# A change to a kernel

A Trainium2 kernel in raw Bass. Each change is traced through the code before it is run; then its result is given, and at the end why.

## The inputs

From the reference program:

~~~python
kernel_name = 'mk_hybrid_d1_jaxref_r4_d6ac92'
~~~

The reference program's inputs, by name, type and shape:

~~~text
L0_attn_a_x: float32 [8, 512, 256]
L0_attn_a_qk_w: float32 [256, 512]
L0_attn_a_qk_b: float32 [512]
L0_attn_a_lepe_w: float32 [3, 256, 256]
L0_attn_a_lepe_b: float32 [256]
L0_attn_b_ln1_w: float32 [256]
L0_attn_b_ln1_b: float32 [256]
L0_attn_b_ln2_w: float32 [256]
L0_attn_b_ln2_b: float32 [256]
L0_attn_b_time_decay: float32 [256]
L0_attn_b_time_first: float32 [256]
L0_attn_b_time_mix_k: float32 [1, 1, 256]
L0_attn_b_time_mix_v: float32 [1, 1, 256]
L0_attn_b_time_mix_r: float32 [1, 1, 256]
L0_attn_b_w_key: float32 [256, 256]
L0_attn_b_w_value: float32 [256, 256]
L0_attn_b_w_recept: float32 [256, 256]
L0_attn_b_w_output: float32 [256, 256]
L0_attn_b_f_time_mix_k: float32 [1, 1, 256]
L0_attn_b_f_time_mix_r: float32 [1, 1, 256]
L0_attn_b_f_w_key: float32 [256, 1024]
L0_attn_b_f_w_recept: float32 [256, 256]
L0_attn_b_f_w_value: float32 [1024, 256]
L0_ffn_gate_w: float32 [8, 256]
L0_ffn_w1: float32 [8, 256, 512]
L0_ffn_w2: float32 [8, 512, 256]
L0_ffn_w3: float32 [8, 256, 512]
~~~

## The kernel

This version passes the check below. Parts that the changes do not touch are left out, as marked.

~~~python
import concourse.bass as bass
from concourse import mybir
from contextlib import ExitStack
from dataclasses import dataclass
F32 = mybir.dt.float32
F32R = mybir.dt.float32r
I32 = mybir.dt.int32
U32 = mybir.dt.uint32
ALU = mybir.AluOpType
ACT = mybir.ActivationFunctionType
AXX = mybir.AxisListType.X
P = 128
B, N, C = 8, 512, 256
TB = N // P
T = B * TB
KC = C // P
HEADS, HD = 8, C // 8
LT = 3
EX, H = 8, 512
HC = H // P
TOPK = 2
NBLK = TOPK * B * N // P + EX - 1
ROWS = T * P + P
RW = C + EX
# ... lines 25 to 30 stand in the diff
EPS_INIT = -1e30
@dataclass
class Constants:
    ident: object
    head_mask: object
    block_mask: object
    neg_half: object
# ... lines 38 to 42 left out
    blocks: object
# ... lines 44 to 61 left out
def wait_apart(engine, sem, value, passed):
    wait_count(engine, sem, value)
    engine.sem_inc(passed, 1)
class OwnSteps:
    def __init__(self, engine, sem, per_round):
        self.engine, self.sem, self.per_round = engine, sem, per_round
        self.base, self.k = 0, 0
    def round(self, r):
        assert self.k in (0, self.per_round), (self.k, self.per_round)
        self.base, self.k = r * self.per_round, 0
    def link(self, ins, passed=None):
        self.k += 1
        ins.then_inc(self.sem, 1)
        self.engine.wait_ge(self.sem, self.base + self.k)
        if passed is not None:
            self.engine.sem_inc(passed, 1)
    def pad(self):
        while self.k < self.per_round:
            self.k += 1
            self.engine.sem_inc(self.sem, 1)
def sequence_tiles(x, b):
    return x[:, bass.ds(b * TB, TB)] if not isinstance(b, int) else x[:, b * TB:(b + 1) * TB]
# ... lines 84 to 89 left out
        last = nc.vector.max(tp[:, j, :], lg[:, j, :])
    own.link(last, passed["dve"])
    for j in range(TB):
        last = nc.vector.max_index(ti[:, j, :], tp[:, j, :], lg[:, j, :])
# ... lines 94 to 100 left out
        last = nc.scalar.activation(ex[:, j, :], lg[:, j, :], ACT.Exp, bias=top[:, j:j + 1], accum_out=total[:, j:j + 1])
# ... lines 102 to 104 left out
        last = nc.scalar.activation(xg[:, j, C:RW], ex[:, j, :], ACT.Copy, scale=total[:, j:j + 1])
# ... lines 106 to 110 left out
def token_rows(table, b):
    first = b * TB * P
    rows = table[first:first + TB * P, :] if isinstance(b, int) else table[bass.ds(first, TB * P), :]
    return rows.rearrange("(t p) c -> p t c", p=P)
def stage_constants(nc, const, tables, vectors, gate, vectors_s, gate_s):
    ident, head_mask, block_mask, neg_half = const.ident, const.head_mask, const.block_mask, const.neg_half
    with ExitStack() as ctx:
        made = ctx.enter_context(nc.semaphore("const_made"))
# ... lines 119 to 121 left out
        cleared = ctx.enter_context(nc.semaphore("const_cleared"))
        written = ctx.enter_context(nc.semaphore("const_written"))
        loaded = ctx.enter_context(nc.semaphore("const_loaded"))
        block = ctx.enter_context(nc.Block())
        @block.gpsimd
        def _(pool):
            nc.gpsimd.memset(neg_half[:], -0.5).then_inc(made, 1)
            nc.gpsimd.memset(ident[:], 0.0).then_inc(made, 1)
            nc.gpsimd.memset(head_mask[:], 1.0 / N).then_inc(made, 1)
            nc.gpsimd.memset(block_mask[:], 1.0 / float(N) ** 0.5).then_inc(made, 1)
            nc.gpsimd.memset(ones_f[:], 1.0).then_inc(made, 1)
            nc.gpsimd.memset(before_f[:], 1.0).then_inc(made, 1)
            nc.gpsimd.memset(const.keep[:], 1.0).then_inc(made, 1)
            pool.wait_ge(made, 7)
            nc.gpsimd.affine_select(out=ident[:], in_=ident[:], compare_op=ALU.not_equal, fill=1.0, base=0,
                                    pattern=[[-1, P]], channel_multiplier=1).then_inc(made, 1)
            pair = HD // 2
            nc.gpsimd.affine_select(out=head_mask[:], in_=head_mask[:], compare_op=ALU.is_ge, fill=0.0, base=0,
                                    pattern=[[-pair, HEADS]], channel_multiplier=1).then_inc(made, 1)
            bm = block_mask[:].rearrange("p (g e) -> p g e", e=HD)
            nc.gpsimd.affine_select(out=bm, in_=bm, compare_op=ALU.is_ge, fill=0.0, base=0,
                                    pattern=[[-HD, P // HD], [0, HD]], channel_multiplier=1).then_inc(made, 1)
            nc.gpsimd.affine_select(out=before_f[:], in_=before_f[:], compare_op=ALU.is_ge, fill=0.0, base=-1,
                                    pattern=[[1, P]], channel_multiplier=-1).then_inc(made, 1)
            nc.gpsimd.memset(const.keep[:].rearrange("p (e t) -> p e t", t=T)[:, :, 0:1], 0.0).then_inc(made, 1)
            pool.wait_ge(made, 12)
            nc.gpsimd.affine_select(out=head_mask[:], in_=head_mask[:], compare_op=ALU.is_ge, fill=0.0,
                                    base=pair - 1, pattern=[[pair, HEADS]], channel_multiplier=-1).then_inc(made, 1)
            nc.gpsimd.affine_select(out=bm, in_=bm, compare_op=ALU.is_ge, fill=0.0, base=HD - 1,
                                    pattern=[[HD, P // HD], [0, HD]], channel_multiplier=-1).then_inc(made, 1)
            nc.gpsimd.iota(const.expert_id[:], pattern=[[1, EX], [0, T]], base=0, channel_multiplier=0,
                           allow_small_or_imprecise_dtypes=True).then_inc(made, 1)
            nc.gpsimd.iota(const.lane[:], pattern=[[1, P]], base=0, channel_multiplier=0,
                           allow_small_or_imprecise_dtypes=True).then_inc(made, 1)
            nc.gpsimd.iota(const.blocks[:], pattern=[[1, BW]], base=0, channel_multiplier=0,
                           allow_small_or_imprecise_dtypes=True).then_inc(made, 1)
            nc.gpsimd.iota(const.lane_of[:], pattern=[[0, 1]], base=0, channel_multiplier=1,
                           allow_small_or_imprecise_dtypes=True).then_inc(made, 1)
            nc.gpsimd.iota(const.token[:], pattern=[[P, T]], base=-T * P, channel_multiplier=1,
                           allow_small_or_imprecise_dtypes=True).then_inc(made, 1)
# ... lines 162 to 169 left out
        def _(sp):
            sp.dma_start(vectors_s[:], vectors).then_inc(loaded, 16)
            sp.dma_start(gate_s[:], gate).then_inc(loaded, 16)
            sp.wait_ge(cleared, 1)
            for table, width in tables:
                sp.dma_start(table[T * P:ROWS, :], zeros[:, 0:width]).then_inc(written, 16)
            sp.wait_ge(written, 16 * len(tables))
            sp.wait_ge(loaded, 32)
def phase_attention(nc, x_dram, qk_w, qk_b, lepe_w, lepe_b, gate_s, cos_t, sin_t,
# ... lines 179 to 184 left out
    with ExitStack() as ctx:
        def sb(name, shape, dt=F32):
            return ctx.enter_context(nc.sbuf_tensor(name, shape, dt))
        def sem(name):
            sems.append(nc.alloc_semaphore(name))
            return sems[-1]
# ... lines 191 to 230 left out
        x0_in, x_in, w_in, tab_in = sem("a_x0_in"), sem("a_x_in"), sem("a_w_in"), sem("a_tab_in")
        own_dve, own_pool = sem("a_own_dve"), sem("a_own_pool")
# ... lines 233 to 257 left out
        def _(sp):
# ... lines 259 to 265 left out
            sp.dma_start(x[:, 2 * TB:, :], xv[:, 2 * TB:, :]).then_inc(x_in, 16)
# ... lines 267 to 270 left out
            def load_piece(b, n):
                wait_count(sp, w_stored[n], 32 * b)
                w, width = ((w1, H), (w3, H), (w2, C))[n]
                sp.dma_start(wraw[n][:].rearrange("p (k n) -> p k n", n=width), matrix(w, b)).then_inc(wraw_in[n], 16)
# ... lines 275 to 279 left out
            def store_x(b):
                sp.wait_ge(x1_ready, 2 * b + 2)
                sp.dma_start(token_rows(x_dram_out, b), sequence_tiles(x, b)).then_inc(x_stored, 16)
            def store_rows(b):
                sp.wait_ge(row_ready, b + 1)
                sp.dma_start(token_rows(normed_dram, b), xg[:]).then_inc(rows_stored, 16)
# ... lines 286 to 379 left out
        def _(pool):
            own = OwnSteps(pool, own_pool, 6)
            def rstd(mvt, shifts, done):
# ... lines 383 to 385 left out
                nc.gpsimd.tensor_tensor(shifts[:], mvt[:, :, 0], mvt[:, :, 1], ALU.mult).then_inc(done, 1)
# ... lines 387 to 398 left out
            def period(b, par):
                own.round(b + 1)
                if not is_first(b):
                    wait_apart(pool, var2_ready, b, passed["pool"])
# ... lines 403 to 409 left out
                if not is_last(b):
                    wait_apart(pool, xn_ready, b + 2, passed["pool"])
                    add_bias(b + 1)
                if has_second(b):
                    wait_apart(pool, var_ready, b + 3, passed["pool"])
                    rstd(mv, shift, rstd_ready)
                for h in range(2):
                    wait_apart(pool, v_ready, 2 * b + h + 1, passed["pool"])
# ... lines 418 to 425 left out
        def _(dve):
# ... lines 427 to 463 left out
            nc.vector.tensor_tensor(lepe_lo[:], lepe_raw[:], lepe_hi[:].bitcast(F32), ALU.subtract).then_inc(lepe_ready, 1)
# ... lines 465 to 468 left out
            def weight_low(b, n):
                dve.wait_ge(whi_ready, 3 * b + n + 1)
                nc.vector.tensor_tensor(wlo[n][:], wraw[n][:], whi[n][:].bitcast(F32), ALU.subtract).then_inc(wlo_ready, 1)
            def softmax_begin(b):
                wait_apart(dve, t_emptied, round_gate(b) + 2, passed["dve"])
# ... lines 474 to 477 left out
            def period(b, par):
# ... lines 479 to 506 left out
                if has_second(b):
                    dve.wait_ge(x_in, 16)
                    wait_apart(dve, xn_ready, b + 2, passed["dve"])
# ... lines 510 to 514 left out
                nc.vector.tensor_tensor(kvb[:], q0[:, 0:C].rearrange("p (k e) -> p k e", k=KC),
                                        block_mask[:].unsqueeze(1).to_broadcast([P, KC, P]), ALU.mult).then_inc(kvb_ready, 1)
# ... lines 517 to 540 left out
        def _(pe):
# ... lines 542 to 547 left out
            def gate_transposes(b):
                pe.wait_ge(xg_ready, b)
                transposes(xg, round_gate(b))
            def gate_products(b):
                pe.wait_ge(t_emptied, round_gate(b) + 1)
                for j in range(TB):
                    for k in range(KC):
                        last = nc.tensor.matmul(tb0[:, j * EX:(j + 1) * EX], xgT[:, k, j * P:(j + 1) * P], gate_s[:, k, :],
                                                start=(k == 0), stop=(k == KC - 1))
                last.then_inc(t_filled, 1)
# ... lines 558 to 621 left out
            gate_transposes(B)
            gate_products(B)
    nc.clear_and_free_semaphores(sems)
    nc.all_engine_barrier()
def over_blocks(engine, body):
    assert NBLK % 4 == 3
    for i in range(7):
        body(i, i % 4)
    with engine.Fori(7, NBLK - 7, 4) as i:
        for n in range(4):
# ... lines 632 to 638 stand in the diff
    GROUPS = T // CH
    CELLS = EX * T
    with ExitStack() as ctx:
        def sb(name, shape, dt=F32):
            return ctx.enter_context(nc.sbuf_tensor(tag + name, shape, dt))
        def sem(name):
            return ctx.enter_context(nc.semaphore(tag + name))
# ... lines 646 to 652 stand in the diff
        earlier, rank, place = (sb(n, [P, EX, T]) for n in ("earlier", "rank", "place"))
        chosen = sb("chosen", [P, TOPK, EX, T])
        counti = sb("counti", [P, EX], I32)
        used, endb, base = (sb(n, [P, EX]) for n in ("used", "endb", "base"))
# ... lines 657 to 667 stand in the diff
        spare = sb("spare", [P, BW])
        xs = [sb(f"xs{i}", [P, RW]) for i in range(NX)]
        score = [sb(f"score{i}", [P, 1]) for i in range(2)]
        scored = sb("scored", [P, EX])
        xT_hi, xT_lo = ([sb(f"xT_{part}{i}", [P, KC * P], F32R) for i in range(2)] for part in ("hi", "lo"))
        g = [sb(f"g{i}", [P, H]) for i in range(2)]
        h = [sb(f"h{i}", [P, H]) for i in range(2)]
        hT_hi, hT_lo = ([sb(f"hT_{part}{i}", [P, HC, P], F32R) for i in range(2)] for part in ("hi", "lo"))
        homes = [chosen[:].rearrange("p k e t -> p (k e t)")] + [t[:].rearrange("p k j b -> p (k j b)") for t in block_hot]
        y = [t[:, 0:C] for t in homes]
        gather_token = [sb(f"gather_token{i}", [P, 1], U32) for i in range(NX)]
        add_token = [sb(f"add_token{i}", [P, 1], U32) for i in range(NX)]
# ... lines 680 to 688 stand in the diff
        loaded = [sem(f"loaded{i}") for i in range(NX)]
        added = sem("added")
        xT_hi_ready, xT_ready, xt_done = sem("xT_hi_ready"), sem("xT_ready"), sem("xt_done")
        a_done, b_done, th_done, y_done = sem("a_done"), sem("b_done"), sem("th_done"), sem("y_done")
        silu_done, h_ready, hT_hi_ready, hT_ready, y_evac = (sem("silu_done"), sem("h_ready"), sem("hT_hi_ready"),
                                                             sem("hT_ready"), sem("y_evac"))
        block = ctx.enter_context(nc.Block())
        def column(t, i):
            return t[:, bass.ds(i, 1)] if not isinstance(i, int) else t[:, i:i + 1]
        def downs(i):
            return i + 1
# ... lines 700 to 752 stand in the diff
                else:
                    pool.wait_ge(row_used, i - NX + 1)
                pool.sem_inc(passed["pool"], 1)
                nc.gpsimd.indirect_dma_start(xs[q][:], None, normed_dram[:],
                                             bass.IndirectOffsetOnAxis(ap=gather_token[q][:], axis=0)
                                             ).then_inc(loaded[q], 16)
            def add(i, q):
                wait_apart(pool, y_evac, i + 1, passed["pool"])
                if not is_first(i):
                    wait_apart(pool, added, 16 * i, passed["pool"])
                nc.gpsimd.indirect_dma_start(x_dram[:], bass.IndirectOffsetOnAxis(ap=add_token[q][:], axis=0),
                                             y[q], None, compute_op=ALU.add).then_inc(added, 16)
# ... lines 765 to 775 left out
            pool.wait_ge(added, 16 * NBLK)
        @block.scalar
        def _(act):
# ... lines 779 to 787 left out
            def evacuate_h(i, par):
                act.wait_ge(th_done, i + 1)
                wait_count(act, y_done, downs(i - 1))
                nc.scalar.activation(hT_hi[par][:].rearrange("p k t -> p (k t)"), th_bank[par][:], ACT.Copy).then_inc(hT_hi_ready, 1)
            def evacuate_y(i, q):
                act.wait_ge(y_done, downs(i + 1))
                if not (isinstance(i, int) and i < NX):
                    act.wait_ge(added, 16 * (i - NX + 1))
# ... lines 796 to 801 left out
            act.wait_ge(table_ready, 1)
# ... lines 803 to 815 left out
            evacuate_y(NBLK - 2, (NBLK - 2) % NX)
            evacuate_h(NBLK - 1, 0)
            evacuate_y(NBLK - 1, (NBLK - 1) % NX)
        @block.vector
        def _(dve):
            own = OwnSteps(dve, own_dve, 0)
            nc.vector.memset(earlier[:, 0:1, 0:1], 0.0)
            own.link(nc.vector.tensor_tensor(hot[:], idx[:].unsqueeze(2).to_broadcast([P, TOPK, EX, T]),
                                             const.expert_id[:].unsqueeze(1).to_broadcast([P, TOPK, EX, T]), ALU.is_equal))
            nc.vector.tensor_tensor(both[:], hot[:, 0, :, :].bitcast(F32), hot[:, 1, :, :].bitcast(F32), ALU.add).then_inc(both_ready, 1)
            dve.wait_ge(count_done, 1)
            cells = earlier[:].rearrange("p e t -> p (e t)")
            own.link(nc.vector.tensor_tensor_scan(cells[:, 1:CELLS], all_count[:, 0:CELLS - 1], const.keep[:, 1:CELLS], 0.0,
                                                  ALU.add, ALU.mult))
            own.link(nc.vector.scalar_tensor_tensor(out=counti[:], in0=all_count[:, T - 1:CELLS:T], scalar=float(P - 1),
# ... lines 831 to 838 stand in the diff
                                                    in1=rank[:], op0=ALU.mult, op1=ALU.add))
            own.link(nc.vector.tensor_tensor(chosen[:], hot[:].bitcast(F32), place[:].unsqueeze(1).to_broadcast([P, TOPK, EX, T]),
                                             ALU.mult))
            own.link(nc.vector.tensor_reduce(posf[:], chosen[:].rearrange("p k e t -> p k t e"), AXX, ALU.add))
            own.link(nc.vector.tensor_copy(posi[:], posf[:]))
            nc.vector.tensor_scalar(lane_at[:], posi[:], P - 1, None, ALU.bitwise_and)
            own.link(nc.vector.tensor_scalar(block_at[:], posi[:], 7, None, ALU.arith_shift_right))
            for n in range(GROUPS):
# ... lines 847 to 849 left out
                nc.vector.tensor_tensor(block_hot[n % DEPTH][:], block_at[:, :, tiles].unsqueeze(3).to_broadcast([P, TOPK, CH, BW]),
                                        const.blocks[:].unsqueeze(1).unsqueeze(1).to_broadcast([P, TOPK, CH, BW]),
                                        ALU.is_equal).then_inc(block_hot_ready, 1)
                nc.vector.tensor_tensor(row_hot[n % DEPTH][:], lane_at[:, :, tiles].unsqueeze(3).to_broadcast([P, TOPK, CH, P]),
                                        const.lane[:].unsqueeze(1).unsqueeze(1).to_broadcast([P, TOPK, CH, P]),
                                        ALU.is_equal).then_inc(row_hot_ready, 1)
            by_block = [P, BW, EX]
            nc.vector.tensor_tensor(begun[:], const.blocks[:].unsqueeze(2).to_broadcast(by_block),
                                    base[:].unsqueeze(1).to_broadcast(by_block), ALU.is_ge)
            dve.wait_ge(sent_used, GROUPS)
            own.link(nc.vector.tensor_scalar(spare[:], token_count[:, 0:BW], 0.0, const.lane_of[:, 0:1], ALU.is_equal, ALU.mult))
            own.link(nc.vector.scalar_tensor_tensor(out=row_token[:], in0=token_count[:, 0:BW], scalar=float(T * P),
# ... lines 862 to 880 stand in the diff
                nc.vector.tensor_copy(xT_hi[par][:], xt_bank[:, 0:C]).then_inc(xT_hi_ready, 1)
                dve.wait_ge(xT_hi_ready, i + 1)
                nc.vector.tensor_tensor(xT_lo[par][:], xt_bank[:, 0:C], xT_hi[par][:].bitcast(F32), ALU.subtract).then_inc(xT_ready, 1)
            def row_scores(i, q):
                hot_here = expert_hot[:, i, :] if isinstance(i, int) else expert_hot[:, bass.ds(i, 1), :].rearrange("p a e -> p (a e)")
                last = nc.vector.scalar_tensor_tensor(out=scored[:], in0=xs[q][:, C:RW], scalar=1.0, in1=hot_here,
                                                      op0=ALU.mult, op1=ALU.mult, accum_out=score[q % 2][:])
                if not (isinstance(i, int) and i >= NBLK - NX):
                    last = nc.vector.tensor_copy(gather_token[q][:], column(row_token, i + NX))
                last.then_inc(row_used, 1)
            def low_h(i, par):
                dve.wait_ge(hT_hi_ready, i + 1)
                nc.vector.tensor_tensor(hT_lo[par][:].rearrange("p k t -> p (k t)"), th_bank[par][:],
                                        hT_hi[par][:].rearrange("p k t -> p (k t)").bitcast(F32), ALU.subtract).then_inc(hT_ready, 1)
            evacuate_x(0, 0)
            row_scores(0, 0)
            def step(i, q):
# ... lines 898 to 906 left out
                nc.vector.scalar_tensor_tensor(out=h[par][:], in0=g[par][:], scalar=score[par][:, 0:1], in1=b_bank[par][:],
                                               op0=ALU.mult, op1=ALU.mult).then_inc(h_ready, 1)
# ... lines 909 to 911 left out
        def _(pe):
            pe.sem_inc(y_done, 1)
# ... lines 914 to 916 left out
            nc.tensor.matmul(all_count[:, 0:CELLS], const.ones[:], m, start=True, stop=True).then_inc(count_done, 1)
# ... lines 918 to 925 left out
            def transpose_x(i, q):
# ... lines 927 to 930 left out
                last.then_inc(xt_done, 1)
# ... lines 932 to 949 left out
            def down(i, par, slot):
# ... lines 951 to 960 left out
                last.then_inc(y_done, 1)
            pe.wait_ge(table_ready, 1)
            pe.reg_load(slot_reg[0], slot_at[0:1, 0:1])
            transpose_x(0, 0)
            def step(i, q):
# ... lines 966 to 973 left out
                if not (isinstance(i, int) and i == NBLK - 1):
                    pe.reg_load(next_reg, column(slot_at, i + 1))
                wait_count(pe, h_ready, i - 1)
                up(1, slot, par, b_bank[par], b_done)
                if not (isinstance(i, int) and i == NBLK - 1):
                    transpose_x(i + 1, (q + 1) % NX)
                if not is_first(i):
                    down(i - 1, 1 - par, slot_of(1 - par))
                if not (isinstance(i, int) and i == NBLK - 1):
                    pe.reg_mov(slot_reg[1 - par], next_reg)
            over_blocks(pe, step)
# ... lines 985 to 991 stand in the diff
        def sb(name, shape, dt=F32):
            return ctx.enter_context(nc.sbuf_tensor("b_" + name, shape, dt))
        def sem(name):
            return ctx.enter_context(nc.semaphore("b_" + name))
        wk_s, wv_s, wr_s, wo_s, wf_s = (sb(f"w{n}", [P, KC, C]) for n in "kvrof")
        fv_s = sb("fv", [P, FCH, C])
# ... lines 998 to 1015 left out
        xfk_hi, xfk_lo = sb("xfk_hi", [P, KC, N], F32R), sb("xfk_lo", [P, KC, N], F32R)
        hT, fs = sb("hT", [P, FCH, N]), sb("fs", [P, 2, N])
        fk_raw = hT[:, 0:KC * F // N, :].rearrange("p (k a) n -> p k (a n)", k=KC)
        xgT = sb("xgT", [P, KC, N])
# ... lines 1020 to 1026 stand in the diff
        own_f, own_m, own_m2, own_e, own_r, own_w, own_g, own_s = (sem("own_" + n) for n in ("f", "m", "m2", "e", "r", "w", "g", "s"))
        own_n, own_2, own_c = sem("own_n"), sem("own_2"), sem("own_c")
        a_ready, xb_added = sem("a_ready"), sem("xb_added")
        fk_hi_ready, fk_lo_ready, halved = sem("fk_hi_ready"), sem("fk_lo_ready"), sem("halved")
        xfk_hi_ready, xfk_lo_ready = sem("xfk_hi_ready"), sem("xfk_lo_ready")
# ... lines 1032 to 1036 left out
        num_ready, g_ready = sem("num_ready"), sem("g_ready")
        wo_done, xb_ready, xn2_ready, mix2_ready = sem("wo_done"), sem("xb_ready"), sem("xn2_ready"), sem("mix2_ready")
        fk_done, h_relu, h_ready, fr_done = sem("fk_done"), sem("h_relu"), sem("h_ready"), sem("fr_done")
        fs_ready, vk_done, sum_ready, x3_ready, xg_ready = (sem("fs_ready"), sem("vk_done"), sem("sum_ready"), sem("x3_ready"),
                                                            sem("xg_ready"))
        block = ctx.enter_context(nc.Block())
        def static(b, value):
            return isinstance(b, int) and b == value
        def round_xn(b):
            return b if isinstance(b, int) and b < 2 else 3 if static(b, 2) else 4 * b - 7
        def round_xn2(b):
            return 2 if static(b, 0) else 4 * b - 1 if static(b, B - 1) else 4 * b
        def round_gate(b):
            return 4 * b + 2 if static(b, B - 1) else 4 * b + 4 if static(b, B - 2) else 4 * b + 5 if static(b, B - 3) else 4 * b + 6
        def has_next(b, n):
            return not (isinstance(b, int) and b + n >= B)
        def has_before(b, n):
            return not (isinstance(b, int) and b < n)
        def over_periods(engine, body):
            body(0)
            body(1)
            with engine.Fori(2, B - 2) as b:
                body(b)
            body(B - 2)
# ... lines 1061 to 1078 stand in the diff
            def store_x(b):
                sp.wait_ge(x3_ready, 2 * b + 2)
                sp.dma_start(token_rows(x_to, b), sequence_tiles(x, b)).then_inc(x_stored, 16)
            def period(b):
                if has_before(b, 2):
                    store_rows(b - 2)
                if has_before(b, 1):
# ... lines 1086 to 1091 left out
        def _(act):
            def normalise(dst, src, scale, bias, done):
                for j in range(TB):
                    last = nc.scalar.activation(dst[:, j, 0:C], src(j), ACT.Identity, bias=bias(j), scale=scale(j))
                last.then_inc(done, 1)
            def norm(b):
                act.wait_ge(rstd_ready, b + 1)
                act.sem_inc(passed["act"], 1)
                normalise(xn, lambda j: tile_of(x, b, j), lambda j: tile_of(scales, b, j)[:, 1:2],
                          lambda j: tile_of(shifts, b, j)[:, 1:2], xn_ready)
            def carry(b):
                wait_count(act, xb_added, b)
                act.wait_ge(rstd_ready, b + 1)
                act.sem_inc(passed["act"], 1)
# ... lines 1106 to 1110 left out
            def route_norm(b):
                act.wait_ge(rstdg_ready, b + 1)
                wait_count(act, rows_stored, 16 * b)
                act.sem_inc(passed["act"], 1)
# ... lines 1115 to 1127 left out
            def evacuate(b, n, dst, src):
                act.wait_ge(kvr_done, 6 * b + n + 1)
                f, scale = (ACT.Tanh, 0.5) if dst is sg else (ACT.Copy, 1.0)
                nc.scalar.activation(dst[:, n % 2, :], xb_[src][:], f, scale=scale).then_inc(kvr_evac, 1)
# ... lines 1132 to 1158 left out
            def hidden(b):
                wait_count(act, vk_done, 2 * b)
                for m in range(FCH):
                    act.wait_ge(fk_done, FCH * b + m + 1)
                    nc.scalar.activation(hT[:, m, :], xb_[m % 4][:], ACT.Relu).then_inc(h_relu, 1)
                    act.wait_ge(h_relu, FCH * b + m + 1)
                    nc.scalar.activation(hT[:, m, :], hT[:, m, :], ACT.Square).then_inc(h_ready, 1)
            def receptance(b):
                wait_count(act, x3_ready, 2 * b)
                for h in range(2):
                    act.wait_ge(fr_done, 2 * b + h + 1)
                    nc.scalar.activation(fs[:, h, :], xb_[4 + h][:], ACT.Tanh, scale=0.5).then_inc(fs_ready, 1)
# ... lines 1171 to 1185 left out
            nc.scalar.activation(decay[:], vec["time_decay"], ACT.Exp).then_inc(prep, 1)
# ... lines 1187 to 1201 left out
            nc.scalar.activation(fv_s[:], fv_s[:], ACT.Copy, scale=0.5).then_inc(halved, 1)
# ... lines 1203 to 1244 left out
        def _(pool):
            def rstd(mvt, shiftt, own, ready, done, b):
                wait_apart(pool, ready, b + 1, passed["pool"])
# ... lines 1248 to 1250 left out
                nc.gpsimd.tensor_tensor(mvt[:, :, 1], mvt[:, :, 1], neg_half[:, 0:TB], ALU.pow).then_inc(own, 1)
                pool.wait_ge(own, 2 * b + 2)
                nc.gpsimd.tensor_tensor(shiftt[:], mvt[:, :, 0], mvt[:, :, 1], ALU.mult).then_inc(done, 1)
            def rstd_in(b):
                wait_apart(pool, var_ready, b + 1, passed["pool"])
# ... lines 1256 to 1258 left out
                nc.gpsimd.tensor_scalar(mv[:, :, 0], mv[:, :, 0], -1.0, None, ALU.mult).then_inc(own_n, 1)
                wait_apart(pool, own_n, 2 * b + 1, passed["pool"])
                nc.gpsimd.tensor_tensor(here, both[:], neg_half[:].rearrange("p (t s) -> p t s", s=2), ALU.pow).then_inc(own_n, 1)
                wait_apart(pool, own_n, 2 * b + 2, passed["pool"])
                nc.gpsimd.tensor_tensor(there, here, mv[:, :, 0:1].to_broadcast([P, TB, 2]), ALU.mult).then_inc(rstd_ready, 1)
            def add_mixed(b):
                wait_apart(pool, xb_ready, 2 * b + 2, passed["pool"])
                xt = sequence_tiles(x, b)
                nc.gpsimd.tensor_tensor(xt, xt, xb[:], ALU.add).then_inc(xb_added, 1)
            def add_channel(b, h):
                wait_apart(pool, xb_added, b + 1, passed["pool"])
                wait_apart(pool, sum_ready, 2 * b + h + 1, passed["pool"])
                first = b * TB + 2 * h
                xt = x[:, first:first + 2, :] if isinstance(b, int) else x[:, bass.ds(first, 2), :]
                nc.gpsimd.tensor_tensor(xt, xt, fs[:, h, :].rearrange("p (t c) -> p t c", c=C), ALU.add).then_inc(x3_ready, 1)
            rstd_in(0)
# ... lines 1275 to 1280 stand in the diff
                if has_next(b, 2):
                    rstd_in(b + 2)
                if has_before(b, 1):
                    add_channel(b - 1, 1)
                    rstd(mvg, shiftg, own_c, varg_ready, rstdg_ready, b - 1)
                if has_next(b, 1):
                    wait_apart(pool, num_ready, b + 2, passed["pool"])
# ... lines 1288 to 1293 left out
        def _(dve):
            f, m_, m2, e_, r_, w_, g_, s_ = (OwnSteps(dve, sm, n) for sm, n in (
# ... lines 1296 to 1322 left out
            def low_key(b):
                dve.wait_ge(xfk_hi_ready, b + 1)
                nc.vector.tensor_tensor(xfk_lo[:], xfk[:], xfk_hi[:].bitcast(F32), ALU.subtract).then_inc(xfk_lo_ready, 1)
# ... lines 1326 to 1357 left out
            def quotient(b):
                dve.wait_ge(kvr_evac, 6 * b + 6)
                r_.link(nc.vector.scalar_tensor_tensor(out=num[:], in0=sg[:], scalar=1.0, in1=num[:], op0=ALU.add, op1=ALU.mult))
                dve.sem_inc(num_ready, 1)
                r_.link(nc.vector.reciprocal(den[:], den[:]))
                nc.vector.tensor_tensor(gT[:], num[:], den[:], ALU.mult).then_inc(g_ready, 1)
            def time_output(b):
                w_.round(b)
                dve.wait_ge(a_ready, b + 1)
                for h in range(2):
                    dve.wait_ge(wo_done, 2 * b + h + 1)
                    t = xb[:, 2 * h:2 * h + 2, :].rearrange("p t c -> p (t c)")
                    nc.vector.tensor_tensor(t, t, xb_[h][:], ALU.add).then_inc(xb_ready, 1)
# ... lines 1371 to 1376 left out
            def softmax_begin(b):
                s_.round(b)
                wait_apart(dve, t_emptied, round_gate(b) + 2, passed["dve"])
# ... lines 1380 to 1383 left out
            def finish(b, h):
                dve.wait_ge(fs_ready, 2 * b + h + 1)
                dve.wait_ge(vk_done, 2 * b + h + 1)
                nc.vector.scalar_tensor_tensor(out=fs[:, h, :], in0=fs[:, h, :], scalar=1.0, in1=xb_[2 + h][:],
                                               op0=ALU.add, op1=ALU.mult).then_inc(sum_ready, 1)
# ... lines 1389 to 1393 left out
            dve.wait_ge(x_in[0], 16)
            begin(0)
            dve.wait_ge(prep, 2)
            nc.vector.tensor_scalar(ndecay[:], decay[:], -1.0, None, ALU.mult).then_inc(prep, 1)
            dve.wait_ge(prep, 3)
            dve.wait_ge(x_in[1], 16)
# ... lines 1400 to 1408 left out
            dve.wait_ge(x_in[2], 16 * (B - 2))
# ... lines 1410 to 1443 left out
        def _(pe):
# ... lines 1445 to 1450 left out
            def token_product(out, src, w, chunks):
                for j in range(2):
                    for i in range(chunks):
                        last = nc.tensor.matmul(out[:, j * C:(j + 1) * C], src(i, j), w[:, i, :],
                                                start=(i == 0), stop=(i == chunks - 1))
                return last
            def cut(src, h):
                return lambda i, j: src[:, i, (2 * h + j) * P:(2 * h + j + 1) * P]
# ... lines 1459 to 1468 left out
            def project_v(b):
                wait_count(pe, sum_ready, 2 * b - 3)
                wait_count(pe, h_relu, FCH * (b - 1))
# ... lines 1472 to 1475 left out
            def time_product(b):
                pe.wait_ge(g_ready, b + 1)
                wait_count(pe, h_relu, FCH * b)
                if static(b, 0):
                    pe.wait_ge(kvr_evac, 6)
                    pe.wait_ge(halved, 1)
                for h in range(2):
                    token_product(xb_[h], cut(gT, h), wo_s, KC).then_inc(wo_done, 1)
            def gate_products(b):
                pe.wait_ge(t_emptied, round_gate(b) + 1)
                for j in range(TB):
                    for i in range(KC):
                        last = nc.tensor.matmul(tbk[0][:, j * EX:(j + 1) * EX], xgT[:, i, j * P:(j + 1) * P], gate_s[:, i, :],
                                                start=(i == 0), stop=(i == KC - 1))
                last.then_inc(t_filled, 1)
# ... lines 1491 to 1503 stand in the diff
                    pe.wait_ge(kvr_evac, 6 * b + 12)
                else:
                    pe.wait_ge(xb_ready, 2 * b + 2)
                if static(b, 0):
                    pe.wait_ge(fk_lo_ready, 1)
                def key_product(m, w, src, start, stop):
                    for i in range(KC):
                        last = nc.tensor.matmul(xb_[m % 4][:], w[:, i, m * P:(m + 1) * P], src[:, i, :],
# ... lines 1512 to 1521 left out
                for m in range(FCH):
                    if m >= 4:
                        pe.wait_ge(h_relu, FCH * b + m - 3)
# ... lines 1525 to 1537 left out
            def period(b):
# ... lines 1539 to 1544 left out
                if has_before(b, 1):
                    value_product(b - 1, 1)
                key_products(b)
                if has_next(b, 2):
# ... lines 1549 to 1552 left out
                if has_next(b, 1):
                    pe.wait_ge(kvr_evac, 6 * b + 8)
                for h in range(2):
                    token_product(xb_[4 + h], cut(xfr, h), wf_s, KC).then_inc(fr_done, 1)
                if static(b, 0):
                    pe.wait_ge(halved, 2)
# ... lines 1559 to 1569 stand in the diff
            gate_products(B - 1)
VECTORS = ("ln1_w", "ln1_b", "ln2_w", "ln2_b", "time_decay", "time_first", "time_mix_k", "time_mix_v", "time_mix_r",
           "f_time_mix_k", "f_time_mix_r")
def build(nc, x_in, qk_w, qk_b, lepe_w, lepe_b, w_key, w_value, w_recept, w_output, f_w_key, f_w_recept, f_w_value,
          w1, w2, w3, gate, vectors, cos_t, sin_t, out):
    x_mid = nc.dram_tensor("x_rows", (ROWS, C), F32, kind="Internal").ap()
    normed = nc.dram_tensor("normed_rows", (ROWS, RW), F32, kind="Internal").ap()
    w_split = nc.dram_tensor("split_weights", (EX, P, 6, PIECE), F32R, kind="Internal").ap()
    with ExitStack() as ctx:
        def sb(name, shape, dt=F32):
            return ctx.enter_context(nc.sbuf_tensor(name, shape, dt))
        idx = sb("chosen_expert", [P, TOPK, T])
        x, xg = sb("x", [P, T, C]), sb("xg", [P, TB, RW])
        const = Constants(
            ident=sb("ident", [P, P]), head_mask=sb("head_mask", [P, HEADS]), block_mask=sb("block_mask", [P, P]),
            neg_half=sb("neg_half", [P, 2 * TB]), keep=sb("keep", [P, EX * T]), ones=sb("ones", [P, P], F32R),
            before=sb("before", [P, P], F32R), expert_id=sb("expert_id", [P, EX, T]), lane=sb("lane", [P, P]),
            blocks=sb("blocks", [P, BW]), lane_of=sb("lane_of", [P, 1]), token=sb("token", [P, T]))
        gate_s = sb("gate", [P, KC, EX])
        vectors_s = sb("vectors", [P, len(VECTORS), KC])
        vec = {name: vectors_s[:, n, :] for n, name in enumerate(VECTORS)}
        bank = [ctx.enter_context(nc.psum_tensor(f"bank{i}", [P, N], F32)) for i in range(8)]
        passed = {engine: ctx.enter_context(nc.semaphore("passed_" + engine)) for engine in ("dve", "pool", "act")}
        stored = [[ctx.enter_context(nc.semaphore(f"{what}_stored{i}")) for what in ("x", "rows")] for i in range(2)]
# ... lines 1594 to 1601 stand in the diff
        "L0_attn_b_w_key", "L0_attn_b_w_value", "L0_attn_b_w_recept", "L0_attn_b_w_output", "L0_attn_b_f_w_key",
        "L0_attn_b_f_w_recept", "L0_attn_b_f_w_value", "L0_ffn_w1", "L0_ffn_w2", "L0_ffn_w3"]
def kernel(**inputs):
    import numpy as _np
# ... lines 1606 to 1623 left out
~~~

## The check

Each version is built for the chip and then run in the instruction-level simulator with its race detector on. The run must end, and the outputs must be finite and agree with the reference within bounds. A version can fail by a data race, a semaphore race, a deadlock, NaN or inf, wrong values, a read of memory that it has not written, or a refusal by the build. The simulator fills memory that was never written with NaN and refuses most reads of bytes that still belong to an earlier tile.

## Change 1, to the kernel above

~~~diff
--- before.py
+++ after.py
@@ -25,6 +25,7 @@
 BW = NBLK + 1
 NS = 4
 PIECE = KC * H
+PIECES = 6
 F = 4 * C
 FCH = F // P
 EPS = 1e-5
@@ -632,7 +633,7 @@
             body(i + n, (3 + n) % 4)
     for i in range(NBLK - 4, NBLK):
         body(i, i % 4)
-def phase_experts(nc, tag, normed_dram, x_dram, stored, w_split, idx, const, bank, passed):
+def phase_experts(nc, tag, normed_dram, x_dram, stored, w_split, idx, const, bank, passed, x_next=None, x_next_in=None):
     a_bank, b_bank, th_bank, xt_bank, y_bank = bank[0:2], bank[2:4], bank[4:6], bank[6], bank[7]
     before_count, all_count, token_count = bank[0], bank[1], bank[2]
     CH, DEPTH, NX = 4, 3, 4
@@ -646,7 +647,7 @@
         ring = sb("ring", [P, NS, 6, PIECE], F32R)
         row_token = sb("row_token", [P, BW], U32)
         ready_at, slot_at = (sb(n, [1, BW], I32) for n in ("ready_at", "slot_at"))
-        expert_of, freed = sb("expert_of", [1, EX], I32), sb("freed", [1, NS], I32)
+        pace = sb("pace", [1, EX, PIECES], I32)
         expert_hot = sb("expert_hot", [P, BW, EX])
         hot = sb("hot", [P, TOPK, EX, T], F32R)
         both = sb("both", [P, EX, T], F32R)
@@ -657,11 +658,8 @@
         posf = sb("posf", [P, TOPK, T])
         posi, lane_at, block_at = (sb(n, [P, TOPK, T], I32) for n in ("posi", "lane_at", "block_at"))
         begun = sb("begun", [P, BW, EX])
-        turn_at = sb("turn_at", [1, BW])
-        taken, numbered, turn = (sb(n, [P, EX]) for n in ("taken", "numbered", "turn"))
-        lower, turns, picked = (sb(n, [1, EX, EX]) for n in ("lower", "turns", "picked"))
-        begun_taken, not_after = sb("begun_taken", [1, BW, EX]), sb("not_after", [1, NS, BW])
-        freed_f = sb("freed_f", [1, NS])
+        past, expert_at = sb("past", [1, BW]), sb("expert_at", [1, BW], I32)
+        floor, behind, paced = (sb(n, [1, EX, PIECES]) for n in ("floor", "behind", "paced"))
         row_hot = [sb(f"row_hot{i}", [P, TOPK, CH, P], F32R) for i in range(DEPTH)]
         block_hot = [sb(f"block_hot{i}", [P, TOPK, CH, BW]) for i in range(DEPTH)]
         sent = [sb(f"sent{i}", [P, TOPK, CH, BW], F32R) for i in range(DEPTH)]
@@ -680,9 +678,8 @@
         own_dve, both_ready, count_done = sem("own_dve"), sem("both_ready"), sem("count_done")
         block_hot_ready, row_hot_ready, sent_ready, sent_used = (sem("block_hot_ready"), sem("row_hot_ready"),
                                                                  sem("sent_ready"), sem("sent_used"))
-        table_ready, token_ready, freed_ready = sem("table_ready"), sem("token_ready"), sem("freed_ready")
-        used_ready, own_pool, expert_ready, taken_ready = (sem("used_ready"), sem("own_pool"), sem("expert_ready"),
-                                                           sem("taken_ready"))
+        table_ready, token_ready, pace_ready, floor_ready = (sem("table_ready"), sem("token_ready"), sem("pace_ready"),
+                                                             sem("floor_ready"))
         x_stored, rows_stored = stored
         slot_in = [sem(f"slot_in{i}") for i in range(NS)]
         w_ready, w_given, row_used = sem("w_ready"), sem("w_given"), sem("row_used")
@@ -700,53 +697,32 @@
         @block.sync
         def _(sp):
             def load(n):
-                e = sp.value_load(expert_of[0:1, n:n + 1], min_val=0, max_val=EX - 1)
-                if n >= NS:
-                    sp.wait_ge(y_done, sp.value_load(freed[0:1, n - NS:n - NS + 1], min_val=1, max_val=BW))
-                split = w_split[bass.ds(e, 1)].rearrange("a p s n -> (a p) s n")
-                for piece in range(6):
+                for piece in range(PIECES):
+                    if n > 0:
+                        sp.wait_ge(y_done, sp.value_load(pace[0:1, n, piece:piece + 1], min_val=1, max_val=BW))
                     for half in range(2):
                         part = slice(half * PIECE // 2, (half + 1) * PIECE // 2)
                         sp.dma_start(ring[:, n % NS, piece, part].bitcast(F32),
-                                     split[:, piece, part].bitcast(F32)).then_inc(slot_in[n % NS], 16)
+                                     w_split[n, :, piece, part].bitcast(F32)).then_inc(slot_in[n % NS], 16)
             def announce(n):
-                sp.wait_ge(slot_in[n % NS], 192 * (n // NS + 1))
+                sp.wait_ge(slot_in[n % NS], 32 * PIECES * (n // NS + 1))
                 sp.sem_inc(w_ready, 1)
-            sp.wait_ge(expert_ready, 1)
             load(0)
             announce(0)
-            sp.wait_ge(xt_done, 2)
-            for n in range(1, NS):
-                load(n)
-            for n in range(1, NS):
-                announce(n)
-            sp.wait_ge(freed_ready, 1)
-            for n in range(NS, EX):
+            sp.wait_ge(pace_ready, 1)
+            for n in range(1, EX):
                 load(n)
                 announce(n)
+            if x_next is not None:
+                sp.wait_ge(added, 16 * NBLK)
+                for b in range(B):
+                    sp.dma_start(sequence_tiles(x_next, b), token_rows(x_dram, b)).then_inc(x_next_in[min(b, 2)], 16)
         @block.gpsimd
         def _(pool):
-            own = OwnSteps(pool, own_pool, 0)
-            number = const.blocks[0:1, 0:EX]
-            def fold(t):
-                for width in (EX // 2, EX // 4, EX // 8):
-                    own.link(nc.gpsimd.tensor_tensor(t[:, :, 0:width], t[:, :, 0:width], t[:, :, width:2 * width], ALU.add))
-            own.link(nc.gpsimd.memset(lower[:], 1.0))
-            own.link(nc.gpsimd.affine_select(out=lower[:], in_=lower[:], compare_op=ALU.is_ge, fill=0.0, base=0,
-                                             pattern=[[1, EX], [-1, EX]], channel_multiplier=0))
-            pool.wait_ge(used_ready, 1)
-            nc.gpsimd.tensor_scalar(taken[:], used[:], 0.0, None, ALU.is_gt).then_inc(taken_ready, 1)
-            pool.wait_ge(taken_ready, 1)
-            own.link(nc.gpsimd.tensor_tensor(turns[:], lower[:], taken[0:1, :].unsqueeze(1).to_broadcast([1, EX, EX]), ALU.mult))
-            fold(turns)
-            own.link(nc.gpsimd.tensor_scalar(turn[0:1, :], turns[:, :, 0], 1.0, None, ALU.subtract))
-            nc.gpsimd.tensor_tensor(numbered[0:1, :], taken[0:1, :], number, ALU.mult)
-            for n in range(EX):
-                last = nc.gpsimd.tensor_scalar(picked[:, n, :], turn[0:1, :], float(n), None, ALU.is_equal)
-            own.link(last)
-            own.link(nc.gpsimd.tensor_tensor(picked[:], picked[:], numbered[0:1, :].unsqueeze(1).to_broadcast([1, EX, EX]), ALU.mult))
-            fold(picked)
-            nc.gpsimd.tensor_copy(expert_of[:], picked[:, :, 0]).then_inc(expert_ready, 1)
+            nc.gpsimd.iota(floor[:], pattern=[[PIECES, EX], [1, PIECES]], base=1 - PIECES, channel_multiplier=0,
+                           allow_small_or_imprecise_dtypes=True).then_inc(floor_ready, 1)
+            nc.gpsimd.iota(behind[:], pattern=[[0, EX], [1, PIECES]], base=1, channel_multiplier=0,
+                           allow_small_or_imprecise_dtypes=True).then_inc(floor_ready, 1)
             def gather(i, q):
                 if isinstance(i, int) and i < NX:
                     pool.wait_ge(token_ready, i + 1)
@@ -831,8 +807,7 @@
                                                     in1=earlier[:, :, T - 1], op0=ALU.add, op1=ALU.add))
             nc.vector.tensor_tensor(rank[:], earlier[:], before_count[:, 0:CELLS].rearrange("p (e t) -> p e t", t=T), ALU.add)
             own.link(nc.vector.tensor_scalar(counti[:], counti[:], 7, None, ALU.arith_shift_right))
-            nc.vector.tensor_copy(used[:], counti[:]).then_inc(used_ready, 1)
-            dve.wait_ge(used_ready, 1)
+            own.link(nc.vector.tensor_copy(used[:], counti[:]))
             own.link(nc.vector.tensor_tensor_scan(endb[:], const.ones[:, 0:EX].bitcast(F32), used[:], 0.0, ALU.mult, ALU.add))
             own.link(nc.vector.tensor_tensor(base[:], endb[:], used[:], ALU.subtract))
             own.link(nc.vector.scalar_tensor_tensor(out=place[:], in0=base[:].unsqueeze(2).to_broadcast([P, EX, T]), scalar=float(P),
@@ -862,19 +837,20 @@
                                                     in1=spare[:], op0=ALU.add, op1=ALU.add))
             for i in range(NX):
                 nc.vector.tensor_copy(gather_token[i][:], column(row_token, i)).then_inc(token_ready, 1)
-            dve.wait_ge(taken_ready, 1)
-            own.link(nc.vector.tensor_tensor(begun_taken[:], begun[0:1], taken[0:1, :].unsqueeze(1).to_broadcast([1, BW, EX]), ALU.mult))
-            own.link(nc.vector.tensor_reduce(turn_at[:], begun_taken[:], AXX, ALU.add))
-            own.link(nc.vector.tensor_scalar(slot_at[:], turn_at[:], 1.0, None, ALU.subtract))
-            nc.vector.tensor_copy(ready_at[:], turn_at[:])
-            nc.vector.tensor_scalar(slot_at[:], slot_at[:], NS - 1, None, ALU.bitwise_and).then_inc(table_ready, 1)
             own.link(nc.vector.tensor_tensor(expert_hot[:], const.blocks[:].unsqueeze(2).to_broadcast(by_block),
                                              endb[:].unsqueeze(1).to_broadcast(by_block), ALU.is_ge))
+            own.link(nc.vector.tensor_reduce(past[:], expert_hot[0:1], AXX, ALU.add))
+            own.link(nc.vector.tensor_scalar(expert_at[:], past[:], float(EX - 1), None, ALU.min))
+            nc.vector.tensor_scalar(ready_at[:], past[:], float(EX - 1), 1.0, ALU.min, ALU.add)
+            nc.vector.tensor_scalar(slot_at[:], expert_at[:], NS - 1, None, ALU.bitwise_and).then_inc(table_ready, 1)
             own.link(nc.vector.tensor_tensor(expert_hot[:], begun[:], expert_hot[:], ALU.subtract))
-            own.link(nc.vector.tensor_tensor(not_after[:], const.blocks[0:1, 1:NS + 1].unsqueeze(2).to_broadcast([1, NS, BW]),
-                                             turn_at[:].unsqueeze(1).to_broadcast([1, NS, BW]), ALU.is_ge))
-            own.link(nc.vector.tensor_reduce(freed_f[:], not_after[:], AXX, ALU.add))
-            nc.vector.tensor_scalar(freed[:], freed_f[:], 1.0, float(BW), ALU.add, ALU.min).then_inc(freed_ready, 1)
+            dve.wait_ge(floor_ready, 2)
+            own.link(nc.vector.tensor_tensor(paced[:, NS:EX, :], endb[0:1, 0:EX - NS].unsqueeze(2).to_broadcast([1, EX - NS, PIECES]),
+                                             behind[:, NS:EX, :], ALU.add))
+            nc.vector.tensor_copy(paced[:, 1:NS, :], floor[:, 1:NS, :])
+            own.link(nc.vector.tensor_tensor(paced[:, NS:EX, :], paced[:, NS:EX, :], floor[:, NS:EX, :], ALU.max))
+            nc.vector.scalar_tensor_tensor(out=pace[:, 1:EX, :], in0=endb[0:1, 0:EX - 1].unsqueeze(2).to_broadcast([1, EX - 1, PIECES]),
+                                           scalar=1.0, in1=paced[:, 1:EX, :], op0=ALU.add, op1=ALU.min).then_inc(pace_ready, 1)
             def evacuate_x(i, par):
                 dve.wait_ge(xt_done, i + 1)
                 wait_count(dve, b_done, i - 1)
@@ -985,7 +961,7 @@
             transpose_h(NBLK - 1, 0)
             down(NBLK - 1, 0, slot_of(0))
 def phase_mix(nc, vec, w_key, w_value, w_recept, w_output, f_w_key, f_w_recept, f_w_value, gate_s,
-              x_from, normed_dram, x_to, x, xg, stored, idx, ident, neg_half, bank, passed):
+              x_in, normed_dram, x_to, x, xg, stored, idx, ident, neg_half, bank, passed):
     tbk, xb_ = bank[0:2], bank[2:8]
     CAP = 60.0
     with ExitStack() as ctx:
@@ -1020,7 +996,6 @@
         lg, tp, df = (sb(n, [P, TB, EX]) for n in ("lg", "tp", "df"))
         ti, total, top = sb("ti", [P, TB, EX], U32), sb("total", [P, TB]), sb("top", [P, TB])
         w_time_in, w_in, prep = sem("w_time_in"), sem("w_in"), sem("prep")
-        x_in = [sem(f"x_in{i}") for i in range(3)]
         x_stored, rows_stored = stored
         top_ready, top_taken, exp_done, total_ready, row_ready = (sem("top_ready"), sem("top_taken"), sem("exp_done"),
                                                                   sem("total_ready"), sem("row_ready"))
@@ -1061,18 +1036,12 @@
             body(B - 1)
         @block.sync
         def _(sp):
-            def load_x(b):
-                sp.dma_start(sequence_tiles(x, b), token_rows(x_from, b)).then_inc(x_in[min(b, 2)], 16)
             def load_weight(dst, src, done):
                 sp.dma_start(dst, src.rearrange("(k p) n -> p k n", p=P)).then_inc(done, 16)
-            load_x(0)
             for dst, src in ((wk_s[:], w_key), (wv_s[:], w_value), (wr_s[:], w_recept)):
                 load_weight(dst, src, w_time_in)
-            load_x(1)
             for dst, src in ((wo_s[:], w_output), (wf_s[:], f_w_recept), (fk_raw, f_w_key), (fv_s[:], f_w_value)):
                 load_weight(dst, src, w_in)
-            for b in range(2, B):
-                load_x(b)
             def store_rows(b):
                 sp.wait_ge(row_ready, b + 1)
                 sp.dma_start(token_rows(normed_dram, b), xg[:]).then_inc(rows_stored, 16)
@@ -1275,6 +1244,7 @@
             nc.gpsimd.memset(cap[:], CAP).then_inc(prep, 1)
             rstd_in(1)
             pool.wait_ge(fk_hi_ready, 1)
+            pool.wait_ge(num_ready, 1)
             nc.gpsimd.tensor_tensor(fk_lo[:], fk_raw, fk_hi[:].bitcast(F32), ALU.subtract).then_inc(fk_lo_ready, 1)
             def period(b):
                 rstd(mv2, shift2, own_2, var2_ready, rstd2_ready, b)
@@ -1491,13 +1461,23 @@
             def gate_transposes(b):
                 pe.wait_ge(xg_ready, b + 1)
                 transposes(xg, round_gate(b))
+            def value_tile(out, src, j):
+                for i in range(FCH):
+                    last = nc.tensor.matmul(out[:, j * C:(j + 1) * C], src(i, j), fv_s[:, i, :], start=(i == 0), stop=(i == FCH - 1))
+                return last
             def value_product(b, h):
                 if h == 1:
                     if has_next(b, 2):
                         pe.wait_ge(kvr_evac, 6 * b + 16)
                     pe.wait_ge(h_relu, FCH * b + FCH)
                 pe.wait_ge(h_ready, FCH * b + FCH)
-                token_product(xb_[2 + h], cut(hT, h), fv_s, FCH).then_inc(vk_done, 1)
+                if static(b, B - 1) and h == 0:
+                    value_tile(xb_[2], cut(hT, 0), 0)
+                    gate_transposes(b - 1)
+                    value_tile(xb_[2], cut(hT, 0), 1).then_inc(vk_done, 1)
+                    gate_products(b - 1)
+                else:
+                    token_product(xb_[2 + h], cut(hT, h), fv_s, FCH).then_inc(vk_done, 1)
             def key_products(b):
                 pe.wait_ge(xfk_hi_ready, b + 1)
                 if has_next(b, 1):
@@ -1559,11 +1539,11 @@
                 value_product(b, 0)
                 if static(b, B - 1):
                     value_product(b, 1)
-                if has_before(b, 1):
+                if has_before(b, 1) and has_next(b, 1):
                     gate_transposes(b - 1)
                 if has_next(b, 1):
                     time_product(b + 1)
-                if has_before(b, 1):
+                if has_before(b, 1) and has_next(b, 1):
                     gate_products(b - 1)
             over_periods(pe, period)
             gate_transposes(B - 1)
@@ -1594,8 +1574,9 @@
         stage_constants(nc, const, ((x_mid, C), (normed, RW), (out, C)), vectors, gate, vectors_s, gate_s)
         phase_attention(nc, x_in, qk_w, qk_b, lepe_w, lepe_b, gate_s, cos_t, sin_t, (w1, w2, w3), w_split, normed, x_mid, x, xg,
                         stored[0], idx, const.ident, const.head_mask, const.block_mask, const.neg_half, bank, passed)
-        phase_experts(nc, "first_", normed, x_mid, stored[0], w_split, idx, const, bank, passed)
-        phase_mix(nc, vec, w_key, w_value, w_recept, w_output, f_w_key, f_w_recept, f_w_value, gate_s, x_mid, normed, out,
+        x_back = [ctx.enter_context(nc.semaphore(f"x_back{i}")) for i in range(3)]
+        phase_experts(nc, "first_", normed, x_mid, stored[0], w_split, idx, const, bank, passed, x, x_back)
+        phase_mix(nc, vec, w_key, w_value, w_recept, w_output, f_w_key, f_w_recept, f_w_value, gate_s, x_back, normed, out,
                   x, xg, stored[1], idx, const.ident, const.neg_half, bank, passed)
         phase_experts(nc, "second_", normed, out, stored[1], w_split, idx, const, bank, passed)
 _INS = ["L0_attn_a_x", "L0_attn_a_qk_w", "L0_attn_a_qk_b", "L0_attn_a_lepe_w", "L0_attn_a_lepe_b",
~~~

### Trace

1. The hunks in order.
- `PIECES = 6`.
- `phase_experts` gains `x_next`, `x_next_in`.
- SBUF: `pace` replaces `expert_of` and `freed`; `past`, `expert_at`, `floor`, `behind`, `paced` replace the turn tables.
- Semaphores: `pace_ready`, `floor_ready` replace `freed_ready`, `used_ready`, `own_pool`, `expert_ready`, `taken_ready`.
- Sync: expert n is loaded in plain order, each piece gated on `y_done`; then x is loaded for the next phase.
- Pool: the expert ordering becomes two iotas.
- Vector: `used` is linked; new tables are made.
- `phase_mix`: takes `x_in` semaphores and drops its x loads; Pool waits on `num_ready`; PE reorders the last period.
- `build`: three `x_back` semaphores.

2. Sizes. NBLK = 2·8·512/128 + 7 = 71 and BW = 72. `begun_taken` (2304 bytes) and `not_after` (1152 bytes) go, and `pace`, `floor`, `behind`, `paced` are 192 bytes each, `past` and `expert_at` 288 each. Space shrinks.

3. Do the block tables name the right expert? `expert_hot` first holds block >= endb[e]; its sum over e is `past`. With endb = 9, 17, ..., block 8 gives 0, block 9 gives 1. A block beyond the last endb gives 8, clipped to 7. `ready_at` = min(past,7)+1 runs 1 to 8, and `announce(n)` brings `w_ready` to n+1. `slot_at` = expert & 3, and the load writes slot `n % NS`. An empty expert is skipped by `past` yet still loaded, so the counts agree. `expert_at` is I32, so the bitwise operation has an integer operand.

4. Are the DVE reads ordered? `expert_hot`, `past` and `expert_at` are each made under `own.link`, which waits. The in-place subtract of `begun` follows the linked reduce that read `expert_hot`. `ready_at` has no increment of its own, but `slot_at` after it carries `table_ready` on the strict FIFO Vector queue. `used` is linked before the scan reads it.

5. Who writes `floor` and `behind`? Pool does, one increment each, and `dve.wait_ge(floor_ready, 2)` needs both. Floor is 6n-5+piece: n=1 gives 1..6, n=4 gives 19..24, n=7 gives 37..42. `paced` rows 1..3 are copied from floor; rows 4..7 are endb[n-4]+1+piece, linked, then the maximum, linked. That last link follows the copy on the same queue, so it covers the copy. `pace` row 0 is unwritten, and `if n > 0` keeps the sync engine from reading it.

6. Can a load overwrite a live slot? `y_done` starts at 1 and down(k) brings it to k+2. Expert n-4 ends with block endb[n-4]-1, so it is free at endb[n-4]+1. The pace is the minimum of something at least that and endb[n-1]+1, which is also at least that. Every ring write therefore follows the last read. The completion target 32·6 = 192 matches twelve DMAs of 16. `announce(n)` comes before the next load, so no two expert loads share a count in flight.

7. Can the cap deadlock? endb[n-1]+1 means down(endb[n-1]-1), issued in step i = endb[n-1] after the ups of block i, which need expert n. If the pace reached the cap for a used expert, PE and SP would wait on each other. It is reached when 6n > endb[n-1], or endb[n-4]+6 > endb[n-1]. There are 8192 assignments, a mean of 1024 per expert, or 8 to 9 blocks. Near balance endb[0]+1 is about 9 against 6; n=4: 34 against 24; n=7: about 60 against 42. The margin is absent only for a strongly skewed router, for instance expert 0 under five blocks. The input draw is not printed; random weights make such skew unlikely, but the fault is real for other data.

8. Are the bounds `min_val=1, max_val=BW` met? The smallest pace is 1 (endb 0 plus 1, or floor 1); the largest is at most endb[6]+1 <= 72. `y_done` ends at 72, so even that is reachable.

9. Does the early `load(0)` race? It reads `w_split`, written in attention, where SP itself waits for those stores on `w_stored` before the phase ends. In the second experts phase nothing has written it since. Removing `expert_ready` leaves no printed wait for it; `own_pool` and `taken_ready` likewise have no printed users left. Pool lines 765 to 775 are left out.

10. The x prefetch. SP waits `added` for 16·71, the final value, and the adds are serialised by Pool's own waits. It then reads `x_mid` into x, an outer buffer that no printed line of the experts phase uses. Increments: `x_back[0]` 16, `x_back[1]` 16, `x_back[2]` 6·16 = 96. `dve.wait_ge(x_in[2], 16 * (B - 2))` wants 96. The semaphores are allocated in the outer stack, so freeing the phase's own does not touch them. Transfers still running at the phase end read `x_mid`, and `phase_mix` writes `out` and `normed`, never `x_mid`. The second call passes no `x_next`.

11. Can Pool's `wait_ge(num_ready, 1)` close a cycle? It needs quotient(0), thus `kvr_evac` 6. `rstd_in(0)` and `rstd_in(1)` are issued before it. PE needs `fk_lo_ready` only in `key_products(0)`. The DVE increments `num_ready` before the reciprocal. Period 0 of Pool already waits for `num_ready` 2 before later work. The DVE prologue is left out, but quotient(0) uses nothing printed that Pool produces after this wait. `hidden(0)` overwrites `fk_raw` only after `fk_done`, which follows `fk_lo_ready`.

12. PE at b = 7. Old order: values 0, values 1, transposes(6), gate(6). New: tile 0, transposes(6), tile 1 with `vk_done` 15, gate(6), then values 1 with `vk_done` 16. Do accumulation groups collide? In `xb_[2]` tile 0 stops before tile 1 starts, and the transposes use `tbk`. Each product still gets one `vk_done` increment.

13. Does this order block? Transposes(6) wait for `xg_ready` 7, which needs x3 of sequence 6, from `value_product(6, 1)`, issued at the start of period 7. Pool does `add_channel(b-1, 1)` and rstd of b-1 within that period. Gate(6) waits `t_emptied` 29, after `vk_done` 15. Middle periods already run values(b,0), transposes(b-1), gate(b-1), with values(b,1) next period, so a DVE that takes `finish(b,1)` next period fits. A DVE order with varg(6) after finish(7,0) would hang. DVE lines 1410 to 1443 are left out. Round numbers 27, 28, 30 stay in order.

14. Operands. Iotas write SBUF from Pool; broadcasts are read operands on partition 0; the loads slice `w_split[n, :, piece, part]` into a [P, 1024/2] shape on both sides. No PSUM is added.

15. Weighing. Nothing printed fails with certainty. Residual risks are the cap in step 7 on skewed routing, and the last-period order in step 13, both hangs. The riskiest new access is the ring overwrite by `load(n)`, closed by `sp.wait_ge(y_done, ...)` on a pace of at least endb[n-4]+1. The forecast is a pass.

Verdict before the run: it passes the check (chance of passing: 77 in 100).

### Result

The version deadlocked.

~~~text
DeadlockException: Deadlock detected!
simulate(): machine quiescent with 6 timeline(s) still parked — deadlock:
  Core 0: PE waits for ACT, ACT waits for SP, SP waits for PE.
  The program has branches, so an instruction said to be still to come may never run.
  Core 0: PE is stuck at I-11663 (EventSemaphore, just before kernel.py:109): second_w_given (Sem221) is 4 and must be >= 5. ACT I-10445 (EventSemaphore, just before kernel.py:772) would add 1, but ACT is stuck at it; 10 more instructions would add to it.
  Core 0: ACT is stuck at I-10445 (EventSemaphore, just before kernel.py:772): second_w_ready (Sem220) is 1 and must be >= 2. SP I-9666 (EventSemaphore, just before kernel.py:702) would add 1, but comes 7 instructions after I-9651, where SP is stuck; 6 more instructions would add to it.
  Core 0: SP is stuck at I-9651 (DMACopy, kernel.py:705): second_y_done (Sem234) is 4 and must be >= 5. PE I-11804 (Matmult, kernel.py:935) would add 1, but comes 51 instructions after I-11663, where PE is stuck; 11 more instructions would add to it.
  Core 0: DVE is stuck at I-10871 (TensorTensor, kernel.py:869): second_hT_hi_ready (Sem237) is 3 and must be >= 4. ACT I-10454 (Activation, kernel.py:767) would add 1, but comes 6 instructions after I-10445, where ACT is stuck; 11 more instructions would add to it.
  Core 0: PL is stuck at I-10165 (EventSemaphore, just before kernel.py:739): second_y_evac (Sem239) is 2 and must be >= 3. ACT I-10448 (Activation, kernel.py:773) would add 1, but comes 2 instructions after I-10445, where ACT is stuck; 12 more instructions would add to it.
~~~

## Trying a fix

Step 7 found this hang. PE, at block 4, wants `second_w_given` 5; ACT wants `second_w_ready` 2; SP, loading expert 1, wants `second_y_done` 5. This fits `endb[0]` = 4: the cap `endb[n-1]+1` names down(3), issued after block 4's ups. `y_done` 4 was still reachable.

~~~diff
--- before.py
+++ after.py
@@ -850,6 +850,9 @@
             nc.vector.tensor_copy(paced[:, 1:NS, :], floor[:, 1:NS, :])
             own.link(nc.vector.tensor_tensor(paced[:, NS:EX, :], paced[:, NS:EX, :], floor[:, NS:EX, :], ALU.max))
-            nc.vector.scalar_tensor_tensor(out=pace[:, 1:EX, :], in0=endb[0:1, 0:EX - 1].unsqueeze(2).to_broadcast([1, EX - 1, PIECES]),
-                                           scalar=1.0, in1=paced[:, 1:EX, :], op0=ALU.add, op1=ALU.min).then_inc(pace_ready, 1)
+            own.link(nc.vector.scalar_tensor_tensor(out=paced[:, 1:EX, :], in0=endb[0:1, 0:EX - 1].unsqueeze(2).to_broadcast([1, EX - 1, PIECES]),
+                                                    scalar=1.0, in1=paced[:, 1:EX, :], op0=ALU.max, op1=ALU.min))
+            own.link(nc.vector.scalar_tensor_tensor(out=paced[:, NS:EX, :], in0=endb[0:1, 0:EX - NS].unsqueeze(2).to_broadcast([1, EX - NS, PIECES]),
+                                                    scalar=1.0, in1=paced[:, NS:EX, :], op0=ALU.add, op1=ALU.max))
+            nc.vector.tensor_copy(pace[:, 1:EX, :], paced[:, 1:EX, :]).then_inc(pace_ready, 1)
             def evacuate_x(i, par):
                 dve.wait_ge(xt_done, i + 1)
~~~

The cap becomes max(`endb[n-1]`, 1), a count PE reaches before the step that first needs expert n. The second operation keeps `endb[n-4]+1`, so no live slot is overwritten. Both links order the in-place updates, no memory is added, and pace stays within 1 and BW. If three consecutive experts were empty after a used one, four slots in plain order would still hang; that is unlikely with this draw. Other faults later in the second phase could be hidden. Chance of passing: 88 in 100.

The patched version passed the check.

The pass confirms that the lower cap ends the cycle for this draw; the patched version was not run on a chip. It cures the fault that the run met by removing an excess wait, and every load keeps its place. The restored floor `endb[n-4]+1` changes a value only where experts n-3 to n-1 are all empty and an earlier expert is used. That is the case that still hangs, so the passing run did not exercise it. The forecast's hang after three empty experts needs the last used one among experts 0 to 3. It stands at the reuse of `ring[:, n % NS, ...]`, which is still to be mended.

## Why change 1 failed

The rule, from the code: a load may wait only for a down that PE issues before the first step that needs that load.

In the starting kernel the first four loads had no such gate. Later ones waited for `freed`, a down issued while the next, already loaded, expert ran.

A chip would hang too (not run): these are real semaphore waits that cannot be met, which the Trainium skill's hang page lists as a cause.

The trace in hindsight. Step 7 found this cycle and then dismissed it: "random weights make such skew unlikely". It assumed 8 to 9 blocks for expert 0, though no printed line bounds a router's count. Its own condition, 6n > endb[n-1], covers five blocks as well, so "under five blocks" was miscounted.

Step 6 accepted the cap for ring safety, and it holds there. It did not ask what happens when experts n-3 to n-1 are empty after a used one, where even endb[n-4]+1 comes too late.

Step 8 checked only that `y_done` ends at 72, which says nothing about whether a value comes before the load it gates. Step 15 then ranked a data-dependent hang as residual.

Step 13's possible hang in the mix phase did not occur: the failing run reached `second_`, and the patched version keeps that order and passed.

To carry over. When loads are paced by a consumer's progress, check that the largest gate value comes from a step issued before the first step that needs the load or one queued behind it, for every count the data may give, such as an expert with few or no blocks.
